# Four gated cross-attention layers with expert and quantised feed-forward blocks

A Trainium2 kernel in raw Bass, and a series of changes to it. Each change is traced through the code, then its result is given.

The kernel takes 896 token rows through gated cross-attention and feed-forward layers, built from `Stage` blocks whose engines are ordered by explicit semaphores. While `attend_short` works on the short context, the `Rotation` helper streams the long context in eight pairs of batches through two-slot buffers and stores rotated keys (`kvt_hi`, `kvt_lo`) and values (`kvn`) in DRAM. `attend_long` then runs 16 batches: SP loads four-slot tiles two batches ahead, PE forms `top_scores` for the next batch, DVE reduces their maxima, and `turn`, `high`, `low` and `shifts` carry the negated maxima into two extra rows of `qm`. PE forms the shifted scores, ACT exponentiates them, and `weigh` accumulates values with a column of ones that yields the row sums. DVE inverts the sums, SP broadcasts them through DRAM into `rsb`, and Pool multiplies them into `ctxT`.

## The inputs

The reference program's inputs, by name, type and shape:

~~~text
x: float32 [16, 56, 256]
ctx_512: float32 [16, 1500, 64]
g_xattn: float32 [4]
g_ffn: float32 [4]
L0_xattn_Wq: float32 [256, 256]
L0_xattn_Wkv_expand: float32 [512, 64]
L0_xattn_Wout: float32 [256, 256]
L0_ffn_Wg: float32 [16, 256]
L0_ffn_W1: float32 [16, 176, 256]
L0_ffn_W2: float32 [16, 256, 176]
L0_ffn_W3: float32 [16, 176, 256]
L0_ffn_W1s: float32 [352, 256]
L0_ffn_W2s: float32 [256, 352]
L0_ffn_W3s: float32 [352, 256]
L1_xattn_Wq: float32 [2048, 256]
L1_xattn_w_kc_q: float32 [16, 128, 192]
L1_xattn_w_kc_kv: float32 [16, 128, 64]
L1_xattn_W_qr: float32 [16, 192, 64]
L1_xattn_W_kr: float32 [16, 64, 64]
L1_xattn_Wo: float32 [256, 2048]
L1_ffn_weight: float8_e4m3fn [256, 256]
L1_ffn_weight_scale: float32 []
L1_ffn_input_scale: bfloat16 []
L2_xattn_Wq: float32 [2048, 256]
L2_xattn_w_kc_q: float32 [16, 128, 192]
L2_xattn_w_kc_kv: float32 [16, 128, 64]
L2_xattn_W_qr: float32 [16, 192, 64]
L2_xattn_W_kr: float32 [16, 64, 64]
L2_xattn_Wo: float32 [256, 2048]
L2_ffn_router_w: float32 [256, 8]
L2_ffn_gate_w: float32 [8, 256, 512]
L2_ffn_up_w: float32 [8, 256, 512]
L2_ffn_down_w: float32 [8, 512, 256]
L3_xattn_Wq: float32 [2048, 256]
L3_xattn_w_kc_q: float32 [16, 128, 192]
L3_xattn_w_kc_kv: float32 [16, 128, 64]
L3_xattn_W_qr: float32 [16, 192, 64]
L3_xattn_W_kr: float32 [16, 64, 64]
L3_xattn_Wo: float32 [256, 2048]
L3_ffn_router_w: float32 [16, 256]
L3_ffn_expert_bias: float32 [16]
L3_ffn_gate_proj: float32 [16, 256, 224]
L3_ffn_up_proj: float32 [16, 256, 224]
L3_ffn_down_proj: float32 [16, 224, 256]
~~~

## The kernel

This version passes the check below. Parts that the changes do not touch are left out, as marked.

~~~python
from contextlib import ExitStack
import numpy as np
import concourse.bass as bass
from concourse import mybir
FP32 = mybir.dt.float32
F32R = mybir.dt.float32r
BF16 = mybir.dt.bfloat16
U8 = mybir.dt.uint8
I32 = mybir.dt.int32
ALU = mybir.AluOpType
ACT = mybir.ActivationFunctionType
AX = mybir.AxisListType
B, S, H, L, D = 16, 56, 256, 1500, 64
NH, K, CQ = 16, 128, 192
T = B * S
NT = T // 128
KC = H // 128
HALF = T // 2
NP = NH // 2
KP = 125
NC = L // KP
SB = 500
NS = L // SB
CG = NC // NS
CQH = CQ // 2
EPS = 1e-5
FP8_MAX = 448.0
DV = D + 1
HH = NH // 2
UNITS = 12
PIECES = 2 * NT
Q4 = L // 4
PARTS = ((0, 0), (0, 1), (1, 0))
# ... lines 34 to 42 left out
class Semaphores:
    EACH = 40
    def __init__(self, nc, stack):
        self.sets = [[stack.enter_context(nc.semaphore(f"set{i}_{n}")) for n in range(self.EACH)] for i in range(2)]
        self.used, self.turn = [0, 0], 0
# ... lines 48 to 57 left out
class Stage:
# ... lines 59 to 66 left out
    def sb(self, name, shape, dt=FP32):
        return self.stack.enter_context(self.nc.sbuf_tensor(f"{self.name}_{name}", shape, dt))
    def sem(self, name):
        if not self.started:
            self.started = True
            self.semaphores.start()
        return self.semaphores.take()
# ... lines 74 to 83 left out
            def _(sp):
                Stage.semaphores.clear_earlier(sp)
                for dst, src in ((G["x"][:, :, :], G["x_in"]), (G["ident"][:, :], G["ident_in"]),
                                 (G["v0"][:, :, :], G["ctx0N"]), (k0[0:64, :], G["ctx0T"]), (k0[64:128, :], G["ctx0T"]),
                                 (G["gate"][:, 0:4], G["g_xattn"].broadcast_to([128, 4])),
                                 (G["gate"][:, 4:8], G["g_ffn"].broadcast_to([128, 4]))):
                    sp.dma_start(dst, src).then_inc(loaded, 16)
            @block.scalar
            def _(act):
                act.wait_ge(loaded, 112)
                act.activation(G["tanh"][:, :], G["gate"][:, :], ACT.Tanh).then_inc(tanh_done, 1)
            @block.vector
            def _(dve):
                dve.wait_ge(loaded, 112)
                dve.tensor_copy(G["k0"][:, 0, :], k0[:, :]).then_inc(k0_done, 1)
                dve.wait_ge(k0_done, 1)
                dve.tensor_tensor(G["k0"][:, 1, :], k0[:, :], G["k0"][:, 0, :].bitcast(FP32),
                                  ALU.subtract).then_inc(k0_done, 1)
class Rotation:
    def __init__(self, G, st):
        self.G = G
        self.cosT, self.sinT = st.sb("cosT", [128, L]), st.sb("sinT", [128, L])
        self.cosN, self.sinN = st.sb("cosN", [KP, NC * D]), st.sb("sinN", [KP, NC * D])
        self.ct, self.cs = st.sb("ct", [128, 2, L]), st.sb("cs", [128, 2, L])
        self.hi, self.lo = st.sb("hi", [128, 2, L], F32R), st.sb("lo", [128, 2, L], F32R)
        self.cn, self.cm = st.sb("cn", [KP, 2, 2, NC * D]), st.sb("cm", [KP, 2, 2, NC * D])
        self.vs = st.sb("vs", [KP, 2, 2, NC, DV])
        self.tables = st.sem("tables")
        self.in_t, self.in_n = ([st.sem(f"{n}{u}") for u in range(2)] for n in ("in_t", "in_n"))
        self.out_t, self.out_n = ([st.sem(f"{n}{u}") for u in range(2)] for n in ("out_t", "out_n"))
        (self.ones, self.sin_n, self.sin_t, self.cos_n, self.cos_t, self.sum_t, self.hi_t, self.lo_t) = (
            st.sem(n) for n in ("ones", "sin_n", "sin_t", "cos_n", "cos_t", "sum_t", "hi_t", "lo_t"))
        self.sum_n = [st.sem(f"sum_n{e}") for e in range(2)]
    def load_tables(self, sp):
        for dst, src in ((self.cosT, "cosT"), (self.sinT, "sinT"), (self.cosN, "cosN"), (self.sinN, "sinN")):
            sp.dma_start(dst[:, :], self.G[src]).then_inc(self.tables, 16)
    def load(self, sp, m, u, fresh):
        if not fresh:
            sp.wait_ge(self.lo_t, m - 1)
            for e in range(2):
                sp.wait_ge(self.sum_n[e], m - 1)
        rows = bass.ds(m * 128, 128)
        sp.dma_start(self.cn[:, u], self.G["ctxN"][bass.ds(m * 2, 2)].rearrange("b p n -> p b n")
                     ).then_inc(self.in_n[u], 16)
        sp.dma_start(self.ct[:, u, :], self.G["ctxT"][rows, :]).then_inc(self.in_t[u], 16)
        sp.dma_start(self.cs[:, u, :], self.G["ctxTs"][rows, :]).then_inc(self.in_t[u], 16)
    def store(self, sp, m, u):
        sp.wait_ge(self.ones, 1)
        for e in range(2):
            sp.wait_ge(self.sum_n[e], m + 1)
        sp.dma_start(self.G["kvn"][bass.ds(m * 2, 2)].rearrange("b p n -> p b n"),
                     self.vs[:, u].rearrange("p b c d -> p b (c d)")).then_inc(self.out_n[u], 16)
        sp.wait_ge(self.lo_t, m + 1)
        rows = bass.ds(m * 128, 128)
        sp.dma_start(self.G["kvt_hi"][rows, :], self.hi[:, u, :].bitcast(FP32)).then_inc(self.out_t[u], 16)
        sp.dma_start(self.G["kvt_lo"][rows, :], self.lo[:, u, :].bitcast(FP32)).then_inc(self.out_t[u], 16)
    def wait_stored(self, sp):
        for u in range(2):
            sp.wait_ge(self.out_t[u], B // 4 * 32)
            sp.wait_ge(self.out_n[u], B // 4 * 16)
    def sines(self, pool, i, m, u):
        pool.wait_ge(self.in_n[u], i * 16 + 16)
        pool.tensor_tensor(self.cm[:, u], self.cn[:, u], self.sinN[:, :].unsqueeze(1).broadcast_to([KP, 2, NC * D]),
                           ALU.mult).then_inc(self.sin_n, 1)
        pool.wait_ge(self.in_t[u], i * 32 + 32)
        pool.tensor_tensor(self.cs[:, u, :], self.cs[:, u, :], self.sinT[:, :], ALU.mult).then_inc(self.sin_t, 1)
    def cosines(self, dve, i, m, u):
        dve.wait_ge(self.in_t[u], i * 32 + 32)
        dve.tensor_tensor(self.ct[:, u, :], self.ct[:, u, :], self.cosT[:, :], ALU.mult).then_inc(self.cos_t, 1)
        dve.wait_ge(self.sin_n, m + 1)
        dve.tensor_tensor(self.cn[:, u], self.cn[:, u], self.cosN[:, :].unsqueeze(1).broadcast_to([KP, 2, NC * D]),
                          ALU.mult).then_inc(self.cos_n, 1)
    def one_columns(self, pool):
        pool.memset(self.vs[:, :, :, :, D:DV], 1.0).then_inc(self.ones, 1)
    def sums(self, dve, i, m, u, fresh):
        dve.wait_ge(self.cos_t, m + 1)
        dve.wait_ge(self.sin_t, m + 1)
        dve.tensor_tensor(self.ct[:, u, :], self.ct[:, u, :], self.cs[:, u, :], ALU.add).then_inc(self.sum_t, 1)
        dve.wait_ge(self.cos_n, m + 1)
        if not fresh:
            dve.wait_ge(self.out_n[u], i * 16)
        cn, cm = (v[:, u].rearrange("p b (c e d) -> p (b c) e d", e=2, d=D // 2) for v in (self.cn, self.cm))
        rows = self.vs[:, u].rearrange("p b c d -> p (b c) d")
        for e in range(2):
            dve.tensor_tensor(rows[:, :, D // 2 * e:D // 2 * e + D // 2], cn[:, :, e], cm[:, :, 1 - e],
                              ALU.add).then_inc(self.sum_n[e], 1)
    def highs(self, act, i, m, u, fresh):
        if not fresh:
            act.wait_ge(self.out_t[u], i * 32)
        act.wait_ge(self.sum_t, m + 1)
        act.activation(self.hi[:, u, :], self.ct[:, u, :], ACT.Copy).then_inc(self.hi_t, 1)
    def lows(self, dve, m, u):
        dve.wait_ge(self.hi_t, m + 1)
        dve.tensor_tensor(self.lo[:, u, :], self.ct[:, u, :], self.hi[:, u, :].bitcast(FP32),
                          ALU.subtract).then_inc(self.lo_t, 1)
class FoldWeights:
    def __init__(self, G, st, l):
        HD = H // NH
# ... lines 182 to 188 left out
    def __getitem__(self, n):
        return self.tiles[n]
    def load(self, sp, loaded):
        for n, tile in self.tiles.items():
            sp.dma_start(tile[:], self.sources[n]).then_inc(loaded, 16)
    def wait(self, sp, loaded):
        sp.wait_ge(loaded, 16 * len(self.tiles))
def normalise(nc, G, name, W=None):
    x, xT, PS, ident = G["x"], G["xT"], G["PS"], G["ident"]
    with Stage(nc, name) as st:
# ... lines 199 to 204 left out
        with nc.Block() as block:
            @block.sync
            def _(sp):
                Stage.semaphores.clear_earlier(sp)
                if W:
                    W.load(sp, weights_in)
                    W.wait(sp, weights_in)
            @block.vector
            def _(dve):
# ... lines 214 to 219 left out
                dve.wait_ge(chain, c.n)
                dve.tensor_scalar(ve[:, :], mv[:, :, 1], EPS, None, ALU.add).then_inc(var_ready, 1)
                dve.wait_ge(sqrt_done, 1)
                c.link(dve.reciprocal(r[:, :], sd[:, :]))
# ... lines 224 to 227 left out
                for i in range(NT):
                    dve.tensor_scalar(xn[:, i, :], x[:, i, :], mv[:, i, 0:1], r[:, i:i + 1],
                                      ALU.subtract, ALU.mult).then_inc(xn_ready, 1)
            @block.scalar
            def _(act):
                act.wait_ge(var_ready, 1)
                act.activation(sd[:, :], ve[:, :], ACT.Sqrt).then_inc(sqrt_done, 1)
                for i in range(NT):
                    act.wait_ge(tr_done, i + 1)
                    act.activation(xT[:, :, 128 * i:128 * i + 128],
                                   PS[i][:, 0:256].rearrange("p (k n) -> p k n", k=KC), ACT.Copy).then_inc(copied, 1)
            @block.tensor
            def _(pe):
                for i in range(NT):
                    pe.wait_ge(xn_ready, i + 1)
                    for k in range(KC):
                        last = pe.transpose(PS[i][:, 128 * k:128 * k + 128], xn[:, i, 128 * k:128 * k + 128],
                                            ident[:, :])
                    last.then_inc(tr_done, 1)
def fold_small(nc, G, W, A, Bm):
    PS = G["PS"]
# ... lines 249 to 253 left out
            def _(sp):
                Stage.semaphores.clear_earlier(sp)
# ... lines 256 to 271 left out
            def _(act):
                for g in range(4):
                    act.wait_ge(a_ready, g + 1)
                    act.activation(A[:, :, 4 * g:4 * g + 4, :],
                                   PS[g][:, :].rearrange("p (k h d) -> p k h d", k=KC, h=4),
                                   ACT.Copy).then_inc(a_done, 1)
            @block.vector
            def _(dve):
                for g in range(4):
                    dve.wait_ge(b_ready, g + 1)
                    dve.tensor_copy(Bm[:, 2 * g:2 * g + 2, :],
                                    PS[4 + g][:, :].rearrange("p (h n) -> p h n", h=2)).then_inc(b_done, 1)
def fold_latent(nc, G, l, W, A, Bm, Q=None, N=None):
    PS = G["PS"]
    rotated = Q is not None
    wq, wqr, wkr, wv, wo, wc = (W[n] for n in ("wq", "wqr", "wkr", "wv", "wo", "wc"))
    with Stage(nc, f"fold{l}") as st:
        M = None if rotated else st.sb("M", [K, NH, D])
# ... lines 290 to 295 left out
            def _(sp):
                Stage.semaphores.clear_earlier(sp)
# ... lines 298 to 373 left out
QUERY_GROUPS = [(2 * m + o, e) for m in range(NP // 2) for e in range(2) for o in range(2)]
# ... lines 375 to 381 left out
            def _(pe):
                for n, (p, e) in enumerate(groups):
                    if n >= 4:
                        pe.wait_ge(lo_done, 2 * (n - 3))
                    for k in range(KC):
                        last = pe.matmul(PS[n % 4][:, 0:HALF],
                                         A[:, k, 2 * p:2 * p + 2, :].rearrange("p h d -> p (h d)"),
                                         xT[:, k, HALF * e:HALF * e + HALF], start=k == 0, stop=k == KC - 1)
                    last.then_inc(q_ready, 1)
# ... lines 391 to 394 left out
    def _(sp):
        Stage.semaphores.clear_earlier(sp)
        store_groups(sp, G, q_all, groups, lo_done, stored)
# ... lines 398 to 412 left out
    def _(act):
        for n, (p, e) in enumerate(groups):
            act.wait_ge(q_ready, n + 1)
            for odd in range(2):
                src, hi, _ = places(n, p, e, odd)
                act.activation(hi, src, ACT.Copy).then_inc(hi_done, 1)
    @block.vector
    def _(dve):
        for n, (p, e) in enumerate(groups):
            dve.wait_ge(hi_done, 2 * n + 2)
            for odd in range(2):
                src, hi, lo = places(n, p, e, odd)
                dve.tensor_tensor(lo, src, hi.bitcast(FP32), ALU.subtract).then_inc(lo_done, 1)
def rotated_queries(nc, G, Q, N, q_all):
    PS, xT = G["PS"], G["xT"]
    with Stage(nc, "q2") as st:
# ... lines 429 to 436 left out
        with nc.Block() as block:
            @block.sync
            def _(sp):
                Stage.semaphores.clear_earlier(sp)
                sp.dma_start(cos[:, :, :], G["cosQ"]).then_inc(tables, 16)
                sp.dma_start(sin[:, :, :], G["sinQ"]).then_inc(tables, 16)
                store_groups(sp, G, q_all, [(p, e) for p, e, odd in units if not odd], lo_done, stored)
# ... lines 444 to 479 left out
            def _(act):
                act.activation(xs[:, 0], xT[:, :, :], ACT.Copy).then_inc(x_high, 1)
                for g in range(len(units) // 2):
                    act.wait_ge(q_ready, 2 * g + 2)
                    for odd in range(2):
                        src, hi, _ = places(g, odd)
                        act.activation(hi, src, ACT.Copy).then_inc(hi_done, 1)
            @block.vector
            def _(dve):
# ... lines 489 to 496 left out
                for u in range(len(units)):
# ... lines 498 to 500 left out
                    for c in range(2):
                        src = PS[4 + u % 2 * 2 + c][0:CQH, 0:HALF].rearrange("p (b s) -> p b s", s=S)
                        for dst, tab in ((tc[:, u % 3, c, :], cos[:, c, :]), (ts[:, u % 3, 1 - c, :], sin[:, 1 - c, :])):
                            dve.tensor_tensor(dst.rearrange("p (b s) -> p b s", s=S), src,
                                              tab.unsqueeze(1).broadcast_to([CQH, B // 2, S]),
                                              ALU.mult).then_inc(mul_done, 1)
                    if u >= 5 and u % 2:
                        lows((u - 5) // 2)
# ... lines 509 to 511 left out
            def _(pool):
                for u in range(len(units)):
                    pool.wait_ge(mul_done, 4 * u + 4)
                    pool.tensor_tensor(tc[:, u % 3], tc[:, u % 3], ts[:, u % 3], ALU.add).then_inc(rot_done, 1)
def attend_short(nc, G, q_all, ctxT):
    PS, ident, k0, v0 = G["PS"], G["ident"], G["k0"], G["v0"]
    SCALE = float(H // NH) ** -0.5
    W0 = 4 * 128
    with Stage(nc, "att0") as st:
# ... lines 521 to 540 left out
        with nc.Block() as block:
            @block.sync
            def _(sp):
                Stage.semaphores.clear_earlier(sp)
                sp.dma_start(mask[:, :, :], G["mask0"]).then_inc(mask_in, 16)
                def step(i, m, u, first, fresh):
                    for s in range(2):
                        if not first:
                            sp.wait_ge(s_ready, 2 * m + s - 1)
                        sp.dma_start(qst[:, s, :].bitcast(FP32),
                                     q_all[bass.ds(2 * m + s, 1)].rearrange("b p n -> (b p) n")).then_inc(q_in[s], 16)
                    if first:
                        rot.load_tables(sp)
# ... lines 554 to 562 left out
                def scores(m, first):
                    for s in range(2):
                        pe.wait_ge(q_in[s], m * 16 + 16)
                        if not first:
                            pe.wait_ge(masked, 2 * m + s - 1)
                        for t in range(NT):
                            for part in range(2):
                                last = pe.matmul(PS[s][:, t * S:t * S + S], qst[:, s, 128 * t:128 * t + 128],
                                                 k0[:, part, bass.ds((2 * m + s) * S, S)],
                                                 start=part == 0, stop=part == 1)
                        last.then_inc(s_ready, 1)
# ... lines 574 to 609 left out
            def _(dve):
                dve.wait_ge(mask_in, 16)
                dve.wait_ge(rot.tables, 64)
                def step(i, m, u, first, fresh):
                    for s in range(2):
                        n = 2 * m + s + 1
                        dve.wait_ge(s_ready, n)
                        dve.tensor_tensor(p[s], PS[s][:, 0:NT * S].rearrange("p (t k) -> p t k", t=NT),
                                          mask[:, :, :], ALU.add).then_inc(masked, 1)
                        dve.wait_ge(masked, n)
                        dve.tensor_reduce(mx[:, s, :], p[s], AX.X, ALU.max).then_inc(maxed, 1)
# ... lines 621 to 626 left out
                    for s in range(2):
                        n = 2 * m + s + 1
                        dve.wait_ge(exp_done, n)
                        dve.tensor_reduce(rs[:, s, :], p[s], AX.X, ALU.add).then_inc(summed, 1)
                        dve.wait_ge(summed, n)
                        dve.reciprocal(rs[:, s, :], rs[:, s, :]).then_inc(inverted, 1)
                    for s in range(2):
                        n = 2 * m + s + 1
                        dve.wait_ge(inverted, n)
                        dve.wait_ge(o_ready, n)
                        dve.tensor_tensor(oc[:, s, 0:NT, :], PS[4 + s][:, 0:NT * D].rearrange("p (t d) -> p t d", t=NT),
                                          rs[:, s, :].unsqueeze(2).broadcast_to([128, NT, D]),
                                          ALU.mult).then_inc(o_scaled, 1)
                    rot.sums(dve, i, m, u, fresh)
                pairs(dve, step)
                rot.lows(dve, B // 2 - 1, 1)
            @block.scalar
            def _(act):
                def step(i, m, u, first, fresh):
# ... lines 646 to 652 left out
                    for s in range(2):
                        if not first:
                            act.wait_ge(placed, 4 * m)
                        act.wait_ge(c_ready, 2 * m + s + 1)
                        for odd in range(2):
# ... lines 658 to 661 left out
            def _(pool):
                pool.memset(oc[:, :, NT, :], 0.0).then_inc(pad_done, 1)
                pool.memset(pw[:, :, NT * S:], 0.0).then_inc(pad_done, 1)
                rot.one_columns(pool)
                pool.wait_ge(rot.tables, 64)
                def place(m):
                    for s in range(2):
                        pool.wait_ge(c_copied, 2 * (2 * m + s) + 2)
                        for odd in range(2):
                            place_context(pool, ctxT, cT[:, s], (2 * m + s) * S, odd, placed)
                            pool.wait_ge(placed, 2 * (2 * m + s) + odd + 1)
                def step(i, m, u, first, fresh):
                    rot.sines(pool, i, m, u)
                    if not first:
                        pool.wait_ge(rot.sin_t, m + 1)
                        place(m - 1)
                pairs(pool, step)
                pool.wait_ge(rot.sin_t, B // 2)
                place(B // 2 - 1)
def copy_context(act, bank, cT, odd, c_copied):
    n = (NT + 1 - odd) // 2
    tiles = cT.rearrange("p h s -> p (h s)").rearrange("p (t r) -> p t r", r=128)
    act.activation(tiles[:, odd:NT:2, :], bank[64 * odd:64 * odd + D, 0:128 * n].rearrange("p (t r) -> p t r", r=128),
                   ACT.Copy).then_inc(c_copied, 1)
def place_context(pool, ctxT, cT, at, odd, placed):
    pool.tensor_copy(ctxT[64 * odd:64 * odd + 64, :, bass.ds(at, S)],
                     cT.rearrange("p (h two) s -> p two h s", two=2)[:, odd]).then_inc(placed, 1)
def attend_long(nc, G, l, ctxT):
    PS = G["PS"]
    with Stage(nc, f"att{l}") as st:
# ... lines 692 to 696 left out
        nm = st.sb("nm", [128, 2, NT])
        nmh, nml = st.sb("nmh", [NT, 2, 128], F32R), st.sb("nml", [NT, 2, 128], F32R)
        rr = st.sb("rr", [D + 1, 4, HALF])
        cu, rsb = st.sb("cu", [128, 2, HALF]), st.sb("rsb", [128, 2, HALF])
        qk_in, v_in, m_in = ([st.sem(f"{n}{s}") for s in range(4)] for n in ("qk_in", "v_in", "m_in"))
        ones, st_ready, exp_done, pv_done, mx_ready, mx_done, nm_ready, nt_ready, high_done, low_done = (
            st.sem(n) for n in ("ones", "st_ready", "exp_done", "pv_done", "mx_ready", "mx_done", "nm_ready", "nt_ready",
                                "high_done", "low_done"))
        cu_done, rr_done, placed = (st.sem(n) for n in ("cu_done", "rr_done", "placed"))
        rs_out = st.sem("rs_out")
        rs_in = [st.sem(f"rs_in{n}") for n in range(4)]
        def emit(eng, batch):
            for s in range(4):
                batch(0, s, s, False)
            with eng.Fori(1, B // 4 - 1) as i:
                for s in range(4):
                    batch(i, s, i * 4 + s, False)
            for s in range(4):
                batch(B // 4 - 1, s, B - 4 + s, s == 3)
        def landed(s, b):
            return (b - s % 4) * 8 + 32
        def known(n, least):
            return isinstance(n, int) and n < least
        with nc.Block() as block:
            @block.sync
            def _(sp):
                Stage.semaphores.clear_earlier(sp)
                sp.wait_ge(ones, 1)
                def load(s, b):
                    for half in range(2):
                        sp.dma_start(kh[64 * half:64 * half + 64, s, :].bitcast(FP32),
                                     G["kvt_hi"][b * D:b * D + D, :]).then_inc(qk_in[s], 16)
                    rows = G["q"][b]
                    sp.dma_start(q[:, s, :].bitcast(FP32), rows).then_inc(qk_in[s], 16)
                    sp.dma_start(qm[0:D, s, :].bitcast(FP32), rows[0:D, :]).then_inc(qk_in[s], 16)
                    sp.dma_start(kl[0:D, s, :].bitcast(FP32),
                                 G["kvt_lo"][b * D:b * D + D, :]).then_inc(qk_in[s], 16)
                    sp.dma_start(v[:, s].rearrange("p c d -> p (c d)"), G["kvn"][b]).then_inc(v_in[s], 16)
                def shifts(s, b):
                    sp.wait_ge(low_done, b + 1)
                    for r, part in enumerate((nmh, nml)):
                        sp.dma_start(qm[D + r:D + r + 1, s, :].rearrange("o (t p) -> o t p", t=NT).bitcast(FP32),
                                     part[:, s % 2, :].bitcast(FP32)).then_inc(m_in[s], 16)
                def scales(e, s, b):
                    hh = 2 * b + e
                    sp.wait_ge(rr_done, hh + 1)
                    if b >= 2:
                        sp.wait_ge(placed, hh - 3)
                    sp.dma_start(G["rs"][hh:hh + 1, :], rr[D:D + 1, hh % 4, :]).then_inc(rs_out, 16)
                    sp.wait_ge(rs_out, 16 * hh + 16)
                    sp.dma_start(rsb[64 * e:64 * e + 64, s % 2, :],
                                 G["rs"][hh:hh + 1, :].broadcast_to([64, HALF])).then_inc(rs_in[hh % 4], 16)
                load(0, 0)
                load(1, 1)
                shifts(0, 0)
                for b in range(B):
                    if b:
                        sp.wait_ge(pv_done, UNITS * b)
                    if b < B - 2:
                        load((b + 2) % 4, b + 2)
                    if b:
                        scales(1, (b - 1) % 4, b - 1)
                    scales(0, b % 4, b)
                    if b < B - 1:
                        shifts((b + 1) % 4, b + 1)
                scales(1, 3, B - 1)
            @block.tensor
            def _(pe):
                def scores(s, b, u):
                    e, j = u // 6, u % 6
                    if not (known(b, 1) and u < 2):
                        pe.wait_ge(exp_done, UNITS * b + u - 1)
                    for part in range(2):
                        if u == 0 and part == 1:
                            pe.wait_ge(m_in[s], landed(s, b))
                        for c in (2 * j, 2 * j + 1):
                            k, rhs = (kh[:, s, :], q[:, s, :]) if part == 0 else (kl[:, s, :], qm[:, s, :])
                            last = pe.matmul(PS[2 * (u % 2) + c % 2][0:KP, 0:HALF], k[:, KP * c:KP * c + KP],
                                             rhs[:, HALF * e:HALF * e + HALF], start=part == 0, stop=part == 1)
                    last.then_inc(st_ready, 1)
                def top_scores(s, b, n):
                    t, h = n // 2, n % 2
                    if n == 0:
                        pe.wait_ge(qk_in[s], (b - s) * 20 + 80)
                        if not known(b, 1):
                            pe.wait_ge(low_done, b)
                    if not (known(b, 1) and n == 0):
                        pe.wait_ge(mx_done, PIECES * b + n)
                    for c in range(2):
                        o = (2 * h + c) * Q4
                        last = pe.matmul(PS[6 + c][:, 0:Q4 + 1], q[:, s, 128 * t:128 * t + 128],
                                         kh[:, s, min(o, L - Q4 - 1):min(o, L - Q4 - 1) + Q4 + 1], start=True, stop=True)
                    last.then_inc(mx_ready, 1)
                def turn(s, b):
                    pe.wait_ge(nm_ready, b + 1)
                    pe.matmul(PS[6][0:NT, 0:128], nm[:, s % 2, :], G["ident"][:, :], start=True,
                              stop=True).then_inc(nt_ready, 1)
                def weigh(s, b, u):
                    e, j = u // 6, u % 6
                    pe.wait_ge(exp_done, UNITS * b + u + 1)
                    if u == 0:
                        pe.wait_ge(v_in[s], (b - s) * 4 + 16)
                    if j == 0 and not known(b, 1):
                        pe.wait_ge(cu_done, 2 * b + e - 1)
                        pe.wait_ge(rr_done, 2 * b + e - 1)
                    for c in (2 * j, 2 * j + 1):
                        last = pe.matmul(PS[4 + e][0:DV, 0:HALF], v[:, s, c, :], p[:, u % 3, c % 2, :],
                                         start=c == 0, stop=c == NC - 1)
                    last.then_inc(pv_done, 1)
                def batch(i, s, b, last):
                    for u in range(UNITS):
                        if u < UNITS - 1:
                            scores(s, b, u + 1)
                        elif not last:
                            scores((s + 1) % 4, b + 1, 0)
                        if not last and u < NT:
                            top_scores((s + 1) % 4, b + 1, 2 * u)
                        if not last and u == 8:
                            turn((s + 1) % 4, b + 1)
                        weigh(s, b, u)
                        if not last and u < NT:
                            top_scores((s + 1) % 4, b + 1, 2 * u + 1)
                for n in range(PIECES):
                    top_scores(0, 0, n)
                turn(0, 0)
                scores(0, 0, 0)
                emit(pe, batch)
            @block.vector
            def _(dve):
                def tops(s, b, over):
                    for n in over:
                        dve.wait_ge(mx_ready, PIECES * b + n + 1)
                        dve.tensor_reduce(top[:, s % 2, n // 2, n % 2:n % 2 + 1],
                                          PS.all[:, 6 * 512:8 * 512].rearrange("p (c k) -> p c k", c=2)[:, :, 0:Q4 + 1],
                                          AX.XY, ALU.max).then_inc(mx_done, 1)
                def shift(s, b):
                    dve.wait_ge(mx_done, PIECES * b + PIECES)
                    dve.tensor_reduce(nm[:, s % 2, :], top[:, s % 2], AX.X, ALU.max, negate=True).then_inc(nm_ready, 1)
                def low(s, b):
                    dve.wait_ge(high_done, b + 1)
                    if not known(b, 2):
                        dve.wait_ge(m_in[(s + 2) % 4], landed(s + 2, b - 2))
                    dve.tensor_tensor(nml[:, s % 2, :], PS[6][0:NT, 0:128], nmh[:, s % 2, :].bitcast(FP32),
                                      ALU.subtract).then_inc(low_done, 1)
                def scale(e, s, b):
                    dve.wait_ge(pv_done, UNITS * b + 6 * e + 6)
                    if not known(b, 2):
                        dve.wait_ge(placed, 2 * b + e - 3)
                    dve.reciprocal(rr[D:D + 1, (2 * s + e) % 4, :], PS[4 + e][D:D + 1, 0:HALF]).then_inc(rr_done, 1)
                def batch(i, s, b, last):
                    if not known(b, 1):
                        scale(1, s - 1, b - 1)
                    if not last:
                        tops((s + 1) % 4, b + 1, range(0, 10))
                    scale(0, s, b)
                    if not last:
                        tops((s + 1) % 4, b + 1, range(10, PIECES))
                        shift((s + 1) % 4, b + 1)
                        low((s + 1) % 4, b + 1)
# ... lines 856 to 861 left out
            def _(act):
                def exps(b, u):
                    act.wait_ge(st_ready, UNITS * b + u + 1)
                    if not (known(b, 1) and u < 3):
                        act.wait_ge(pv_done, UNITS * b + u - 2)
                    a = 2 * (u % 2)
                    act.activation(p[:, u % 3],
                                   PS.all[0:KP, a * 512:a * 512 + 1024].rearrange("p (c k) -> p c k", c=2)[:, :, 0:HALF],
                                   ACT.Exp).then_inc(exp_done, 1)
                def numerators(e, s, b):
                    act.wait_ge(pv_done, UNITS * b + 6 * e + 6)
                    if not known(b, 2):
                        act.wait_ge(placed, 2 * b + e - 3)
                    act.activation(cu[64 * e:64 * e + 64, s % 2, :], PS[4 + e][0:D, 0:HALF],
                                   ACT.Copy).then_inc(cu_done, 1)
                def high(s, b):
                    act.wait_ge(nt_ready, b + 1)
                    if not known(b, 2):
                        act.wait_ge(m_in[(s + 2) % 4], landed(s + 2, b - 2))
                    act.activation(nmh[:, s % 2, :], PS[6][0:NT, 0:128], ACT.Copy).then_inc(high_done, 1)
                def batch(i, s, b, last):
                    for u in range(1, UNITS):
                        exps(b, u)
                        if u == 9 and not last:
                            high((s + 1) % 4, b + 1)
                        if u == 1 and not known(b, 1):
                            numerators(1, s - 1, b - 1)
                        if u == 7:
                            numerators(0, s, b)
                    if not last:
                        exps(b + 1, 0)
                high(0, 0)
                exps(0, 0)
                emit(act, batch)
                numerators(1, 3, B - 1)
            @block.gpsimd
            def _(pool):
                pool.memset(kl[D:D + 2, :, :].bitcast(FP32), 1.0).then_inc(ones, 1)
                def place(e, s, b):
                    pool.wait_ge(cu_done, 2 * b + e + 1)
                    pool.wait_ge(rs_in[(2 * b + e) % 4], b // 2 * 16 + 16)
                    a, r = (m[64 * e:64 * e + 64, s % 2, :].rearrange("p (h s) -> p h s", s=S) for m in (cu, rsb))
                    pool.tensor_tensor(ctxT[64 * e:64 * e + 64, :, b * S:b * S + S], a, r, ALU.mult).then_inc(placed, 1)
                for b in range(B):
                    for e in range(2):
                        place(e, b % 4, b)
def project_out(nc, G, l, Bm, ctxT):
    PS, x = G["PS"], G["x"]
    with Stage(nc, f"out{l}") as st:
        o_ready, x_done = st.sem("o_ready"), st.sem("x_done")
        with nc.Block() as block:
            @block.sync
            def _(sp):
                Stage.semaphores.clear_earlier(sp)
            @block.tensor
            def _(pe):
                for t in range(NT):
                    for h in range(NP):
                        last = pe.matmul(PS[t][:, 0:H], ctxT[:, h, 128 * t:128 * t + 128], Bm[:, h, :],
                                         start=h == 0, stop=h == NP - 1)
                    last.then_inc(o_ready, 1)
            @block.vector
            def _(dve):
                for t in range(NT):
                    dve.wait_ge(o_ready, t + 1)
                    dve.scalar_tensor_tensor(x[:, t, :], PS[t][:, 0:H], G["tanh"][:, l:l + 1], x[:, t, :],
                                             ALU.mult, ALU.add).then_inc(x_done, 1)
def route(nc, G, l, E, top, kind, rows, groups_per_expert):
    PS, xT, ident = G["PS"], G["xT"], G["ident"]
    with Stage(nc, f"route{l}") as st:
# ... lines 932 to 943 left out
        with nc.Block() as block:
            @block.sync
            def _(sp):
                Stage.semaphores.clear_earlier(sp)
                for dst, src in loads:
                    sp.dma_start(dst, src).then_inc(in_w, 16)
                sp.wait_ge(tr_copied, 2)
                sp.dma_start(G["comb"][0:rows * groups_per_expert, :].rearrange("(e g) n -> e g n", e=rows),
                             combT[:, :].unsqueeze(1).broadcast_to([rows, groups_per_expert, T])).then_inc(stored, 16)
                sp.wait_ge(stored, 16)
            @block.tensor
# ... lines 955 to 968 left out
            def _(act):
                act.wait_ge(to_exp, 1)
                act.activation(e[:, :, :], (lg if kind == "sigmoid" else e)[:, :, :], ACT.Exp,
                               scale=-1.0 if kind == "sigmoid" else 1.0).then_inc(exp_done, 1)
                for g, (a, b) in enumerate(((0, 512), (512, T))):
                    act.wait_ge(tr_ready, g + 1)
                    act.activation(combT[:, a:b], PS[1 + g][0:rows, 0:b - a], ACT.Copy).then_inc(tr_copied, 1)
            @block.vector
            def _(dve):
# ... lines 978 to 1014 left out
                if kind == "sigmoid":
                    dve.tensor_tensor(comb[:, :, 0:E], e[:, :, :], rank[:, :, :], ALU.mult).then_inc(comb_ready, 1)
                    return
                c.link(dve.tensor_tensor(key[:, :, :], e[:, :, :], rank[:, :, :], ALU.mult))
# ... lines 1019 to 1021 left out
                dve.tensor_tensor(comb[:, :, 0:E], key[:, :, :], z[:, :].unsqueeze(2).broadcast_to(wide),
                                  ALU.mult).then_inc(comb_ready, 1)
def experts(nc, G, l, chunks, group_rows, W):
    PS, xT, x, ident = G["PS"], G["xT"], G["x"], G["ident"]
    GU = 2 * KC * 128
    groups = 128 // group_rows
    with Stage(nc, f"moe{l}") as st:
# ... lines 1029 to 1043 left out
        w_dram = G[f"L{l}_experts"]
        def emit(eng, chunk):
            chunk(0, 0, True, True)
            chunk(0, 1, False, True)
            done = (chunks - 1) // 2
            with eng.Fori(1, done) as i:
                for s in range(2):
                    chunk(i, s, False, True)
            for c in range(2 * done, chunks):
                chunk(done, c % 2, False, c < chunks - 1)
        def following(i, s):
            return (i, 1) if s == 0 else (i + 1, 0)
        with nc.Block() as block:
            @block.sync
            def _(sp):
                Stage.semaphores.clear_earlier(sp)
                def chunk(i, s, first, more):
                    c = 2 * i + s
                    if not isinstance(i, int) or i:
                        sp.wait_ge(d_split, c - 1)
                    sp.dma_start(raw[:, s, :], w_dram[bass.ds(c * 128, 128), :]).then_inc(w_in[s], 16)
                    if not isinstance(i, int) or i:
                        sp.wait_ge(comb_done, 2 * c - 2)
                    sp.dma_start(cb[:, s, :], G["comb"][bass.ds(c * groups, groups), :].unsqueeze(1)
                                 .broadcast_to([groups, group_rows, T])).then_inc(cb_in[s], 16)
                emit(sp, chunk)
                if W:
                    W.load(sp, weights_in)
                    W.wait(sp, weights_in)
# ... lines 1073 to 1148 left out
            def _(pool):
                def chunk(i, s, first, more):
                    pool.wait_ge(cb_in[s], i * 16 + 16)
                    for e in range(2):
                        n = 2 * (2 * i + s) + e
                        pool.wait_ge(silu_done, n + 1)
                        pool.tensor_tensor(sc[:, e, :], sg[:, e, :], cb[:, s, HALF * e:HALF * e + HALF],
                                           ALU.mult).then_inc(comb_done, 1)
                emit(pool, chunk)
            @block.vector
            def _(dve):
# ... lines 1160 to 1167 left out
                def chunk(i, s, first, more):
                    c = 2 * i + s
                    for e in range(2):
                        n = 2 * c + e
                        dve.wait_ge(comb_done, n + 1)
                        dve.tensor_tensor(hf[:, e, :], PS[2 * e + 1][:, 0:HALF], sc[:, e, :],
                                          ALU.mult).then_inc(h_made, 1)
                        if more:
                            (gu_part if e == 0 else d_part)(c + 1, 1 - s)
# ... lines 1177 to 1187 left out
                for t in range(NT):
                    dve.wait_ge(tr_ready, t + 1)
                    dve.scalar_tensor_tensor(x[:, t, :], PS[t % 4][:, 0:H], G["tanh"][:, 4 + l:5 + l], x[:, t, :],
                                             ALU.mult, ALU.add).then_inc(x_done, 1)
def quantised_linear(nc, G, W):
    PS, xT, x = G["PS"], G["xT"], G["x"]
# ... lines 1194 to 1203 left out
            def _(sp):
                Stage.semaphores.clear_earlier(sp)
                sp.dma_start(w8[:, :, :], G["L1_w8"]).then_inc(in_w, 16)
                sp.dma_start(s16[:, :], G["L1_in_scale"].broadcast_to([128, 1])).then_inc(in_w, 16)
                sp.dma_start(ws[:, :], G["L1_w_scale"].broadcast_to([128, 1])).then_inc(in_w, 16)
                W.load(sp, weights_in)
                W.wait(sp, weights_in)
# ... lines 1211 to 1239 left out
            def _(pe):
                pe.wait_ge(q_ready, 1)
                pe.wait_ge(w_ready, 1)
                for t in range(NT):
                    for k in range(KC):
                        last = pe.matmul(PS[t][:, 0:H], q[:, k, 128 * t:128 * t + 128], wb[:, k, :],
                                         start=k == 0, stop=k == KC - 1)
                    last.then_inc(o_ready, 1)
# ... lines 1248 to 1252 left out
MOE = {
# ... lines 1254 to 1257 left out
CHUNKS = {0: 25, 2: 32, 3: 28}
def program(nc, G, out):
    with ExitStack() as stack:
        def sb(name, shape, dt=FP32):
            return stack.enter_context(nc.sbuf_tensor(name, shape, dt))
        G["comb"] = nc.dram_tensor("comb_rows", [19 * 11, T], FP32, kind="Internal").ap()
        G["kvt_hi"] = nc.dram_tensor("kvt_hi", [B * D, L], FP32, kind="Internal").ap()
        G["kvt_lo"] = nc.dram_tensor("kvt_lo", [B * D, L], FP32, kind="Internal").ap()
        G["kvn"] = nc.dram_tensor("kvn", [B, KP, NC * DV], FP32, kind="Internal").ap()
        G["rs"] = nc.dram_tensor("rs_rows", [2 * B, HALF], FP32, kind="Internal").ap()
        G["q"] = nc.dram_tensor("q_rows", [B, 128, NH * S], FP32, kind="Internal").ap()
        G["x"], G["xT"] = sb("x", [128, NT, H]), sb("xT", [128, KC, T])
        G["ident"], G["gate"], G["tanh"] = sb("ident", [128, 128]), sb("gate", [128, 8]), sb("tanh", [128, 8])
        G["PS"] = Banks(stack.enter_context(nc.psum_tensor("banks", [128, 8 * 512], FP32)))
# ... lines 1272 to 1279 left out
                def _(sp):
                    Stage.semaphores.clear_earlier(sp)
                    sp.dma_start(out, G["x"][:, :, :]).then_inc(stored, 16)
                    sp.wait_ge(stored, 16)
# ... lines 1284 to 1292 left out
def attention(nc, G, l):
    with Stage(nc, f"keep{l}") as keep:
# ... lines 1295 to 1298 left out
        with Stage(nc, f"mats{l}") as st:
            if l == 2:
                Q, N = st.sb("Q", [128, 2, NH, KC, CQ], F32R), st.sb("N", [CQH, 2, NH, D])
            else:
                A = st.sb("A", [128, KC, NH, D])
            with Stage(nc, f"weights{l}") as weights:
                W = FoldWeights(G, weights, l)
# ... lines 1306 to 1332 left out
def laid_out(i):
# ... lines 1334 to 1342 left out
    a = {
        "x_in": c(i["x"].reshape(NT, 128, H).transpose(1, 0, 2)),
        "ctxT": by_width(ctx), "ctxTs": by_width(swapped), "ctxN": by_key(ctx),
        "cosT": c(np.tile(cos.T, (2, 1))), "sinT": c(np.tile(sin.T, (2, 1))),
# ... lines 1347 to 1357 left out
    HD = H // NH
# ... lines 1359 to 1396 left out
def kernel(**inputs):
# ... lines 1398 to 1401 left out
    for name, a in laid_out({k: np.asarray(v) for k, v in inputs.items()}).items():
        arrays[f"{name}_dram"] = a
        G[name] = nc.dram_tensor(f"{name}_dram", a.shape, mybir.dt.from_np(a.dtype), kind="ExternalInput").ap()
    out = nc.dram_tensor("out_dram", (128, NT, H), FP32, kind="ExternalOutput").ap()
# ... lines 1406 to 1409 left out
~~~

## The check

Each version is built for the chip and then run in the instruction-level simulator with its race detector on. The run must end, and the outputs must be finite and agree with the reference within bounds. A version can fail by a data race (a PSUM bank conflict among them), a semaphore race, a deadlock, NaN or inf, wrong values, a read of memory that it has not written, or a refusal by the build. The simulator fills memory that was never written with NaN and refuses most reads of bytes that still belong to an earlier tile.

## Change 1, to the kernel above

~~~diff
--- before.py
+++ after.py
@@ -111,17 +111,15 @@
         self.tables = st.sem("tables")
         self.in_t, self.in_n = ([st.sem(f"{n}{u}") for u in range(2)] for n in ("in_t", "in_n"))
         self.out_t, self.out_n = ([st.sem(f"{n}{u}") for u in range(2)] for n in ("out_t", "out_n"))
-        (self.ones, self.sin_n, self.sin_t, self.cos_n, self.cos_t, self.sum_t, self.hi_t, self.lo_t) = (
-            st.sem(n) for n in ("ones", "sin_n", "sin_t", "cos_n", "cos_t", "sum_t", "hi_t", "lo_t"))
-        self.sum_n = [st.sem(f"sum_n{e}") for e in range(2)]
+        (self.ones, self.sin_n, self.sin_t, self.cos_n, self.cos_t, self.sum_t, self.sum_n, self.hi_t, self.lo_t) = (
+            st.sem(n) for n in ("ones", "sin_n", "sin_t", "cos_n", "cos_t", "sum_t", "sum_n", "hi_t", "lo_t"))
     def load_tables(self, sp):
         for dst, src in ((self.cosT, "cosT"), (self.sinT, "sinT"), (self.cosN, "cosN"), (self.sinN, "sinN")):
             sp.dma_start(dst[:, :], self.G[src]).then_inc(self.tables, 16)
     def load(self, sp, m, u, fresh):
         if not fresh:
             sp.wait_ge(self.lo_t, m - 1)
-            for e in range(2):
-                sp.wait_ge(self.sum_n[e], m - 1)
+            sp.wait_ge(self.sum_n, 2 * m - 2)
         rows = bass.ds(m * 128, 128)
         sp.dma_start(self.cn[:, u], self.G["ctxN"][bass.ds(m * 2, 2)].rearrange("b p n -> p b n")
                      ).then_inc(self.in_n[u], 16)
@@ -129,8 +127,7 @@
         sp.dma_start(self.cs[:, u, :], self.G["ctxTs"][rows, :]).then_inc(self.in_t[u], 16)
     def store(self, sp, m, u):
         sp.wait_ge(self.ones, 1)
-        for e in range(2):
-            sp.wait_ge(self.sum_n[e], m + 1)
+        sp.wait_ge(self.sum_n, 2 * m + 2)
         sp.dma_start(self.G["kvn"][bass.ds(m * 2, 2)].rearrange("b p n -> p b n"),
                      self.vs[:, u].rearrange("p b c d -> p b (c d)")).then_inc(self.out_n[u], 16)
         sp.wait_ge(self.lo_t, m + 1)
@@ -166,7 +163,7 @@
         rows = self.vs[:, u].rearrange("p b c d -> p (b c) d")
         for e in range(2):
             dve.tensor_tensor(rows[:, :, D // 2 * e:D // 2 * e + D // 2], cn[:, :, e], cm[:, :, 1 - e],
-                              ALU.add).then_inc(self.sum_n[e], 1)
+                              ALU.add).then_inc(self.sum_n, 1)
     def highs(self, act, i, m, u, fresh):
         if not fresh:
             act.wait_ge(self.out_t[u], i * 32)
~~~

The change replaces the pair of semaphores `sum_n[0]` and `sum_n[1]` with one `sum_n` that both half-width adds in `sums` increment, and doubles the waits on it. Two things are to be checked: whether `store`'s wait of `2 * m + 2` holds until both halves of `vs[:, u]` are written, and whether `load`'s wait of `2 * m - 2` covers every earlier read of `cn[:, u]`.

In `sums`, the loop `for e in range(2)` writes columns 0–31 and then 32–63 of `vs[:, u]`, and each add carries `.then_inc(self.sum_n, 1)`. Pairs 0 to m therefore contribute 2(m + 1) = 2m + 2 increments, all attached to VectorE adds. The Trainium skill's page "PSUM — Partial Sum Buffer" states that VectorE's queue is strict FIFO, and the adds of pair m + 1 stand behind those of pair m. A count of 2m + 2 thus means that both halves of pair m are written, and column `D` is covered by `sp.wait_ge(self.ones, 1)`.

`load` for pair m refills the slot last used by pair m - 2. `cn[:, u]` is read by Pool in `sines`, multiplied in place in `cosines` after `dve.wait_ge(self.sin_n, m + 1)`, and read by the two adds after `dve.wait_ge(self.cos_n, m + 1)`.

The second add of pair m - 2 is the last of these readers, and it brings `sum_n` to 2(m - 2) + 2 = 2m - 2, the value waited for. The refill follows every read.

Verdict: it passes the check.

Result: the version passed the check.

## Change 2, on top of change 1

~~~diff
--- before.py
+++ after.py
@@ -700,8 +700,7 @@
             st.sem(n) for n in ("ones", "st_ready", "exp_done", "pv_done", "mx_ready", "mx_done", "nm_ready", "nt_ready",
                                 "high_done", "low_done"))
         cu_done, rr_done, placed = (st.sem(n) for n in ("cu_done", "rr_done", "placed"))
-        rs_out = st.sem("rs_out")
-        rs_in = [st.sem(f"rs_in{n}") for n in range(4)]
+        rs_out, rs_in = ([st.sem(f"{n}{e}") for e in range(2)] for n in ("rs_out", "rs_in"))
         def emit(eng, batch):
             for s in range(4):
                 batch(0, s, s, False)
@@ -722,13 +721,14 @@
                 def load(s, b):
                     for half in range(2):
                         sp.dma_start(kh[64 * half:64 * half + 64, s, :].bitcast(FP32),
-                                     G["kvt_hi"][b * D:b * D + D, :]).then_inc(qk_in[s], 16)
-                    rows = G["q"][b]
+                                     G["kvt_hi"][bass.ds(b * D, D), :]).then_inc(qk_in[s], 16)
+                    rows = G["q"][bass.ds(b, 1)].rearrange("b p n -> (b p) n")
                     sp.dma_start(q[:, s, :].bitcast(FP32), rows).then_inc(qk_in[s], 16)
                     sp.dma_start(qm[0:D, s, :].bitcast(FP32), rows[0:D, :]).then_inc(qk_in[s], 16)
                     sp.dma_start(kl[0:D, s, :].bitcast(FP32),
-                                 G["kvt_lo"][b * D:b * D + D, :]).then_inc(qk_in[s], 16)
-                    sp.dma_start(v[:, s].rearrange("p c d -> p (c d)"), G["kvn"][b]).then_inc(v_in[s], 16)
+                                 G["kvt_lo"][bass.ds(b * D, D), :]).then_inc(qk_in[s], 16)
+                    sp.dma_start(v[:, s].rearrange("p c d -> p (c d)"),
+                                 G["kvn"][bass.ds(b, 1)].rearrange("b p n -> (b p) n")).then_inc(v_in[s], 16)
                 def shifts(s, b):
                     sp.wait_ge(low_done, b + 1)
                     for r, part in enumerate((nmh, nml)):
@@ -737,25 +737,26 @@
                 def scales(e, s, b):
                     hh = 2 * b + e
                     sp.wait_ge(rr_done, hh + 1)
-                    if b >= 2:
+                    if not known(b, 2):
                         sp.wait_ge(placed, hh - 3)
-                    sp.dma_start(G["rs"][hh:hh + 1, :], rr[D:D + 1, hh % 4, :]).then_inc(rs_out, 16)
-                    sp.wait_ge(rs_out, 16 * hh + 16)
+                    sp.dma_start(G["rs"][bass.ds(hh, 1), :], rr[D:D + 1, (2 * s + e) % 4, :]).then_inc(rs_out[e], 16)
+                    sp.wait_ge(rs_out[e], b * 16 + 16)
                     sp.dma_start(rsb[64 * e:64 * e + 64, s % 2, :],
-                                 G["rs"][hh:hh + 1, :].broadcast_to([64, HALF])).then_inc(rs_in[hh % 4], 16)
+                                 G["rs"][bass.ds(hh, 1), :].broadcast_to([64, HALF])).then_inc(rs_in[e], 16)
+                def batch(i, s, b, last):
+                    if not known(b, 1):
+                        sp.wait_ge(pv_done, UNITS * b)
+                    if not (isinstance(i, int) and i and s > 1):
+                        load((s + 2) % 4, b + 2)
+                    if not known(b, 1):
+                        scales(1, s - 1, b - 1)
+                    scales(0, s, b)
+                    if not last:
+                        shifts((s + 1) % 4, b + 1)
                 load(0, 0)
                 load(1, 1)
                 shifts(0, 0)
-                for b in range(B):
-                    if b:
-                        sp.wait_ge(pv_done, UNITS * b)
-                    if b < B - 2:
-                        load((b + 2) % 4, b + 2)
-                    if b:
-                        scales(1, (b - 1) % 4, b - 1)
-                    scales(0, b % 4, b)
-                    if b < B - 1:
-                        shifts((b + 1) % 4, b + 1)
+                emit(sp, batch)
                 scales(1, 3, B - 1)
             @block.tensor
             def _(pe):
@@ -838,7 +839,7 @@
                 def scale(e, s, b):
                     dve.wait_ge(pv_done, UNITS * b + 6 * e + 6)
                     if not known(b, 2):
-                        dve.wait_ge(placed, 2 * b + e - 3)
+                        dve.wait_ge(rs_out[e], 16 * (b - 1))
                     dve.reciprocal(rr[D:D + 1, (2 * s + e) % 4, :], PS[4 + e][D:D + 1, 0:HALF]).then_inc(rr_done, 1)
                 def batch(i, s, b, last):
                     if not known(b, 1):
@@ -896,12 +897,13 @@
                 pool.memset(kl[D:D + 2, :, :].bitcast(FP32), 1.0).then_inc(ones, 1)
                 def place(e, s, b):
                     pool.wait_ge(cu_done, 2 * b + e + 1)
-                    pool.wait_ge(rs_in[(2 * b + e) % 4], b // 2 * 16 + 16)
+                    pool.wait_ge(rs_in[e], b * 16 + 16)
                     a, r = (m[64 * e:64 * e + 64, s % 2, :].rearrange("p (h s) -> p h s", s=S) for m in (cu, rsb))
-                    pool.tensor_tensor(ctxT[64 * e:64 * e + 64, :, b * S:b * S + S], a, r, ALU.mult).then_inc(placed, 1)
-                for b in range(B):
+                    pool.tensor_tensor(ctxT[64 * e:64 * e + 64, :, bass.ds(b * S, S)], a, r, ALU.mult).then_inc(placed, 1)
+                def batch(i, s, b, last):
                     for e in range(2):
-                        place(e, b % 4, b)
+                        place(e, s, b)
+                emit(pool, batch)
 def project_out(nc, G, l, Bm, ctxT):
     PS, x = G["PS"], G["x"]
     with Stage(nc, f"out{l}") as st:
~~~

The change moves `attend_long`'s SP and Pool batch loops into `emit`, splits `rs_out` and regroups `rs_in` by `e`, and makes `scale` wait on `rs_out[e]`. Two things are to be checked: whether `place`'s wait on `rs_in[e]` passes only once that batch's half of `rsb` has landed, and whether `scale`'s wait on `rs_out[e]` keeps each `rr` slot until its DMA has read it.

Each batch's `rsb` DMA for one `e` adds 16 to the same `rs_in[e]`: batch 0 takes `rs_in[0]` to 16 and batch 1 takes it to 32. Pool's `place(0, 0, 0)` waits for 16. SP issues batch 1's DMA after `rr_done` reaches 3 and `rs_out[0]` reaches 32. Its `placed` wait is skipped by `if not known(b, 2)`, SP never waits on `rs_in`, and neither count needs a placement by Pool.

Both broadcasts can therefore be in flight while Pool waits. The Trainium skill's page "DMA: Bandwidth & Descriptors" says that a later DMA's engine completions can fill the count of an earlier one on a shared semaphore. The 16 does not prove that batch 0's half of `rsb` landed. For b ≥ 1, the next DMA's `placed` wait is 2b + e - 1, which can still leave placement 2b + e unfinished.

An `rr` slot returns after two batches. Batch b - 2's DMA takes `rs_out[e]` to 16(b - 1), the value `scale` waits for, and SP waits out each such DMA, so that place holds. The race is on `rs_in[0]`.

Verdict: it fails with a semaphore race.

Result: the version failed with a semaphore race.

~~~text
SemaphoreRace: SP (I-2961) increments semaphore 167:set1_27 from 16 to 32 and is not ordered after Pool (I-6762)'s wait for it >= 16, which can be met by SP (I-2943) (incremented it to 16) and also by this update: on hardware the wait may pass after either.
~~~

## Change 3, on top of change 1

~~~diff
--- before.py
+++ after.py
@@ -700,8 +700,7 @@
             st.sem(n) for n in ("ones", "st_ready", "exp_done", "pv_done", "mx_ready", "mx_done", "nm_ready", "nt_ready",
                                 "high_done", "low_done"))
         cu_done, rr_done, placed = (st.sem(n) for n in ("cu_done", "rr_done", "placed"))
-        rs_out = st.sem("rs_out")
-        rs_in = [st.sem(f"rs_in{n}") for n in range(4)]
+        rs_out, rs_in = ([st.sem(f"{n}{e}") for e in range(2)] for n in ("rs_out", "rs_in"))
         def emit(eng, batch):
             for s in range(4):
                 batch(0, s, s, False)
@@ -722,13 +721,14 @@
                 def load(s, b):
                     for half in range(2):
                         sp.dma_start(kh[64 * half:64 * half + 64, s, :].bitcast(FP32),
-                                     G["kvt_hi"][b * D:b * D + D, :]).then_inc(qk_in[s], 16)
-                    rows = G["q"][b]
+                                     G["kvt_hi"][bass.ds(b * D, D), :]).then_inc(qk_in[s], 16)
+                    rows = G["q"][bass.ds(b, 1)].rearrange("b p n -> (b p) n")
                     sp.dma_start(q[:, s, :].bitcast(FP32), rows).then_inc(qk_in[s], 16)
                     sp.dma_start(qm[0:D, s, :].bitcast(FP32), rows[0:D, :]).then_inc(qk_in[s], 16)
                     sp.dma_start(kl[0:D, s, :].bitcast(FP32),
-                                 G["kvt_lo"][b * D:b * D + D, :]).then_inc(qk_in[s], 16)
-                    sp.dma_start(v[:, s].rearrange("p c d -> p (c d)"), G["kvn"][b]).then_inc(v_in[s], 16)
+                                 G["kvt_lo"][bass.ds(b * D, D), :]).then_inc(qk_in[s], 16)
+                    sp.dma_start(v[:, s].rearrange("p c d -> p (c d)"),
+                                 G["kvn"][bass.ds(b, 1)].rearrange("b p n -> (b p) n")).then_inc(v_in[s], 16)
                 def shifts(s, b):
                     sp.wait_ge(low_done, b + 1)
                     for r, part in enumerate((nmh, nml)):
@@ -737,12 +737,22 @@
                 def scales(e, s, b):
                     hh = 2 * b + e
                     sp.wait_ge(rr_done, hh + 1)
-                    if b >= 2:
+                    if not known(b, 2):
                         sp.wait_ge(placed, hh - 3)
-                    sp.dma_start(G["rs"][hh:hh + 1, :], rr[D:D + 1, hh % 4, :]).then_inc(rs_out, 16)
-                    sp.wait_ge(rs_out, 16 * hh + 16)
+                    sp.dma_start(G["rs"][bass.ds(hh, 1), :], rr[D:D + 1, (2 * s + e) % 4, :]).then_inc(rs_out[e], 16)
+                    sp.wait_ge(rs_out[e], b * 16 + 16)
                     sp.dma_start(rsb[64 * e:64 * e + 64, s % 2, :],
-                                 G["rs"][hh:hh + 1, :].broadcast_to([64, HALF])).then_inc(rs_in[hh % 4], 16)
+                                 G["rs"][bass.ds(hh, 1), :].broadcast_to([64, HALF])).then_inc(rs_in[e], 16)
+                def batch(i, s, b, last):
+                    if not known(b, 1):
+                        sp.wait_ge(pv_done, UNITS * b)
+                    if not (isinstance(i, int) and i and s > 1):
+                        load((s + 2) % 4, b + 2)
+                    if not known(b, 1):
+                        scales(1, s - 1, b - 1)
+                    scales(0, s, b)
+                    if not last:
+                        shifts((s + 1) % 4, b + 1)
                 load(0, 0)
                 load(1, 1)
                 shifts(0, 0)
@@ -838,7 +848,7 @@
                 def scale(e, s, b):
                     dve.wait_ge(pv_done, UNITS * b + 6 * e + 6)
                     if not known(b, 2):
-                        dve.wait_ge(placed, 2 * b + e - 3)
+                        dve.wait_ge(rs_out[e], 16 * (b - 1))
                     dve.reciprocal(rr[D:D + 1, (2 * s + e) % 4, :], PS[4 + e][D:D + 1, 0:HALF]).then_inc(rr_done, 1)
                 def batch(i, s, b, last):
                     if not known(b, 1):
@@ -896,12 +906,13 @@
                 pool.memset(kl[D:D + 2, :, :].bitcast(FP32), 1.0).then_inc(ones, 1)
                 def place(e, s, b):
                     pool.wait_ge(cu_done, 2 * b + e + 1)
-                    pool.wait_ge(rs_in[(2 * b + e) % 4], b // 2 * 16 + 16)
+                    pool.wait_ge(rs_in[e], b * 16 + 16)
                     a, r = (m[64 * e:64 * e + 64, s % 2, :].rearrange("p (h s) -> p h s", s=S) for m in (cu, rsb))
-                    pool.tensor_tensor(ctxT[64 * e:64 * e + 64, :, b * S:b * S + S], a, r, ALU.mult).then_inc(placed, 1)
-                for b in range(B):
+                    pool.tensor_tensor(ctxT[64 * e:64 * e + 64, :, bass.ds(b * S, S)], a, r, ALU.mult).then_inc(placed, 1)
+                def batch(i, s, b, last):
                     for e in range(2):
-                        place(e, b % 4, b)
+                        place(e, s, b)
+                emit(pool, batch)
 def project_out(nc, G, l, Bm, ctxT):
     PS, x = G["PS"], G["x"]
     with Stage(nc, f"out{l}") as st:
~~~

The change indexes `rs_out` and `rs_in` by `e`, makes `scale` wait on `rs_out[e]`, and moves Pool's loop into `emit`, while SP keeps its Python loop beside an uncalled `batch`. Two things are to be checked: whether `scale` rewrites an `rr` slot only after its DMA has read it, and whether `rs_in[e]` reaches `b * 16 + 16` only when batch `b`'s `rsb` half has landed.

`scale` writes `rr` slot `(2 * s + e) % 4`, so a slot returns after two batches with the same `e`. Batch b - 2's DMA out of that slot takes `rs_out[e]` to 16(b - 1), which is what `scale` waits for. SP follows each of these DMAs with `sp.wait_ge(rs_out[e], b * 16 + 16)`, so two never overlap on one semaphore. The slot is read before it is rewritten. The uncalled `batch` in SP emits nothing.

`rs_in[0]` counts the `rsb` DMAs of `e` = 0 for all 16 batches: to 16 for batch 0, to 32 for batch 1. In SP's Python loop, `scales(0, 1, 1)` skips its `placed` wait because `known(1, 2)` is true, and it waits only on `rr_done` and `rs_out[0]`, neither of which depends on a placement by Pool.

Batch 1's broadcast can thus be in flight while `place(0, 0, 0)` still waits for 16. By the Trainium skill's page "DMA: Bandwidth & Descriptors", its early engine completions can fill that count before batch 0's data has landed. Pool's wait on `rs_in[0]` is a semaphore race.

Verdict: it fails with a semaphore race.

Result: the version failed with a semaphore race.

~~~text
SemaphoreRace: SP (I-2961) increments semaphore 167:set1_27 from 16 to 32 and is not ordered after Pool (I-6661)'s wait for it >= 16, which can be met by SP (I-2943) (incremented it to 16) and also by this update: on hardware the wait may pass after either.
~~~
